# A change to a kernel

A Trainium2 kernel in raw Bass. Each change is traced through the code before it is run; then its result is given, and at the end why.

## The inputs

From the reference program:

~~~python
kernel_name = 'mk_decoder_postln_d4_seqx_r8_5ed7bc'
~~~

The reference program's inputs, by name, type and shape:

~~~text
x: float32 [16, 256, 128]
ctx_1024: float32 [16, 64, 128]
mask_BxS2_bk0: bool [16, 64]
mask_BxS_bk0: bool [16, 256]
mask_Bx1x1xS2_ff0: float32 [16, 1, 1, 64]
L0_attn_W_f: float32 [128, 128]
L0_attn_b_f: float32 [128]
L0_attn_W_i: float32 [128, 128]
L0_attn_b_i: float32 [128]
L0_attn_W_h: float32 [128, 128]
L0_attn_b_h: float32 [128]
L0_xattn_Wq: float32 [128, 128]
L0_xattn_Wkv: float32 [256, 128]
L0_xattn_Wout: float32 [128, 128]
L0_xattn_bout: float32 [128]
L0_ffn_clip_x: float32 [1]
L0_ffn_clip_down: float32 [1]
L0_ffn_w_gate: float32 [352, 128]
L0_ffn_w_up: float32 [352, 128]
L0_ffn_w_down: float32 [128, 352]
L1_attn_Wq: float32 [128, 128]
L1_attn_bq: float32 [128]
L1_attn_Wk: float32 [128, 128]
L1_attn_bk: float32 [128]
L1_attn_Wv: float32 [128, 128]
L1_attn_bv: float32 [128]
L1_attn_Wo: float32 [128, 128]
L1_attn_bo: float32 [128]
L1_xattn_Wq: float32 [128, 1024]
L1_xattn_Wkv: float32 [128, 2048]
L1_xattn_Wout: float32 [1024, 128]
L1_xattn_bout: float32 [128]
L1_ffn_gate_w: float32 [8, 128]
L1_ffn_ln_w: float32 [128]
L1_ffn_ln_b: float32 [128]
L1_ffn_fc1s: float32 [8, 512, 128]
L1_ffn_b1s: float32 [8, 512]
L1_ffn_fc2s: float32 [8, 128, 512]
L1_ffn_b2s: float32 [8, 128]
L2_attn_in_proj: float32 [128, 64]
L2_attn_out_proj: float32 [64, 128]
L2_attn_frequencies: float32 [64]
L2_attn_decays: float32 [64]
L2_attn_ss_W: float32 [128, 128]
L2_attn_ss_b: float32 [128]
L2_attn_gate_W: float32 [128, 128]
L2_attn_gate_b: float32 [128]
L2_attn_fin_W: float32 [128, 128]
L2_attn_fin_b: float32 [128]
L2_xattn_Wq: float32 [128, 128]
L2_xattn_bq: float32 [128]
L2_xattn_Wk: float32 [128, 128]
L2_xattn_bk: float32 [128]
L2_xattn_Wv: float32 [128, 128]
L2_xattn_bv: float32 [128]
L2_xattn_Wo: float32 [128, 128]
L2_xattn_bo: float32 [128]
L2_ffn_rhs: float32 [128, 128]
L3_attn_Wq: float32 [128, 128]
L3_attn_bq: float32 [128]
L3_attn_Wk: float32 [128, 128]
L3_attn_bk: float32 [128]
L3_attn_Wv: float32 [128, 256]
L3_attn_bv: float32 [256]
L3_attn_Wg: float32 [128, 256]
L3_attn_bg: float32 [256]
L3_attn_Wo: float32 [256, 128]
L3_attn_bo: float32 [128]
L3_xattn_cq_w: float32 [128, 128]
L3_xattn_cq_b: float32 [128]
L3_xattn_ck_w: float32 [128, 128]
L3_xattn_ck_b: float32 [128]
L3_xattn_cv_w: float32 [128, 128]
L3_xattn_cv_b: float32 [128]
L3_xattn_co_w: float32 [128, 128]
L3_xattn_co_b: float32 [128]
L3_xattn_co_g: float32 [128]
L3_xattn_co_be: float32 [128]
L3_xattn_sq_w: float32 [128, 128]
L3_xattn_sq_b: float32 [128]
L3_xattn_sk_w: float32 [128, 128]
L3_xattn_sk_b: float32 [128]
L3_xattn_sv_w: float32 [128, 128]
L3_xattn_sv_b: float32 [128]
L3_xattn_so_w: float32 [128, 128]
L3_xattn_so_b: float32 [128]
L3_xattn_so_g: float32 [128]
L3_xattn_so_be: float32 [128]
L3_xattn_fi_w: float32 [128, 512]
L3_xattn_fi_b: float32 [512]
L3_xattn_fo_w: float32 [512, 128]
L3_xattn_fo_b: float32 [128]
L3_xattn_fo_g: float32 [128]
L3_xattn_fo_be: float32 [128]
L3_ffn_w1_w: float32 [512, 128]
L3_ffn_w1_s: float32 [512]
L3_ffn_w2_w: float32 [512, 128]
L3_ffn_w2_s: float32 [512]
L3_ffn_h1_w: float32 [512, 512]
L3_ffn_h1_s: float32 [512]
L3_ffn_h2_w: float32 [512, 512]
L3_ffn_h2_s: float32 [512]
L3_ffn_w3_w: float32 [128, 512]
L3_ffn_w3_s: float32 [128]
~~~

## The kernel

This version passes the check below. Parts that the changes do not touch are left out, as marked.

~~~python
from contextlib import ExitStack
import numpy as np
import concourse.bass as bass
from concourse import mybir
ALU = mybir.AluOpType
ACT = mybir.ActivationFunctionType
AX = mybir.AxisListType.X
F32 = mybir.dt.float32
BF16 = mybir.dt.bfloat16
U32 = mybir.dt.uint32
I32 = mybir.dt.int32
U8 = mybir.dt.uint8
P = 128
B, S, D = 16, 256, 128
KV = 64
H, DK = 16, 8
TOK = B * S
G = 2
T = G * S
NT = T // P
ITERS = B // G
# ... lines 22 to 26 left out
class Signals:
    def __init__(self, ctx, nc, name, **steps):
        self.name, self.sem, self.place, self.total, self.next = name, {}, {}, {}, {}
        for engine, names in steps.items():
            names = names.split()
            self.sem[engine] = ctx.enter_context(nc.semaphore(f"{name}_{engine}"))
# ... lines 33 to 35 left out
    def up(self, engine, step):
        assert self.place[engine, step] == self.next[engine], (self.name, engine, step)
        self.next[engine] = (self.next[engine] + 1) % self.total[engine]
        return self.sem[engine], 1
    def done(self, engine, step, n):
        return self.sem[engine], n * self.total[engine] + self.place[engine, step] + 1
# ... lines 42 to 59 left out
COLUMNS = ["ss_b", "gate_b", "fin_b", "l2x_bq", "l2x_bk", "l2x_bv", "l2x_bo", "ret_bq", "ret_bk", "ret_bqs", "ret_bks", "ret_bg0", "ret_bg1", "ret_bo",
# ... lines 61 to 73 left out
CH = 3
QG = 2 * CH + 1
TINY = 1e-30
class WeightQuant:
    def __init__(self, ctx, nc, mem, natural, scales):
        self.mem, self.natural, self.scales = mem, natural, scales
        self.sig = Signals(ctx, nc, "weights", dve="max min max_d min_d amax scale inv norm norm_d magic whole",
                           pe="first second", act="copy0 copy1 copy2")
    def dve(self, dve):
        m, sg, nat, sc = self.mem, self.sig, self.natural, self.scales
# ... lines 84 to 104 left out
        m, sg = self.mem, self.sig
# ... lines 106 to 114 left out
        m, sg = self.mem, self.sig
# ... lines 116 to 122 left out
class GlobalScale:
    def __init__(self, ctx, nc, name, buf, clip):
        self.buf, self.clip = buf, clip
        self.sig = Signals(ctx, nc, name, dve="max min amax product scale inv", pool="all", act="sigmoid")
    def act(self, act):
        act.activation(self.buf[:, 3:4], self.clip, ACT.Sigmoid).then_inc(*self.sig.up("act", "sigmoid"))
    def pool(self, pool):
        b = self.buf
        pool.wait_ge(*self.sig.done("dve", "amax", 0))
        pool.partition_all_reduce(b[:, 2:3], b[:, 0:1], P, bass.bass_isa.ReduceOp.max)\
            .then_inc(*self.sig.up("pool", "all"))
    def dve(self, dve, source, negated=False):
        b, sg = self.buf, self.sig
        first, second = source if negated else (source, source)
# ... lines 137 to 155 left out
class QuantUp:
    def __init__(self, ctx, nc, mem, xscale, wscales):
        self.mem, self.xscale, self.wscales = mem, xscale, wscales
        self.setup = Signals(ctx, nc, "up_setup", dve="scales run negative")
        self.sig = Signals(ctx, nc, "up", pe="p0 p1 p2", act="s0 s1 s2 save",
                           dve="q1 q2 q3 u0 n0 u1 n1 u2 n2")
# ... lines 162 to 174 left out
        m, sg = self.mem, self.sig
# ... lines 176 to 192 left out
        m, sg = self.mem, self.sig
# ... lines 194 to 200 left out
        m, sg = self.mem, self.sig
# ... lines 202 to 208 left out
class QuantDown:
    def __init__(self, ctx, nc, mem, hscale, wscales):
        self.mem, self.hscale, self.wscales = mem, hscale, wscales
        self.setup = Signals(ctx, nc, "down_setup", dve="scale")
# ... lines 213 to 225 left out
FC = FF // P
class Choice:
    CHUNKS = 4
    def __init__(self, ctx, nc, mem, probs, tri, bits, iota, token, block):
# ... lines 230 to 249 left out
        bank = m.Z[:, 0:n]
# ... lines 251 to 263 left out
        for it in range(BITS):
# ... lines 265 to 281 left out
        before, total, scan, out = (x.rearrange("p (t e) -> p t e", e=EXPERTS) for x in work)
# ... lines 283 to 363 left out
        for it in range(BITS):
# ... lines 365 to 392 left out
class Experts:
    ROW = D + EXPERTS
    BUFFERS = 3
    def __init__(self, ctx, nc, mem, w1, b1, w2, b2, gain, shift, rows, total):
# ... lines 397 to 475 left out
    def act(self, act):
# ... lines 477 to 483 left out
        def gelu(e):
            if e >= 2:
                act.wait_ge(*rs.done("pe", "o", e - 2))
            for c in range(FC):
                act.wait_ge(*hd.done("pe", f"h{c}", e))
                act.activation(self.hidden(e, c), m.S[c // 2][:, c % 2, :], ACT.Gelu_apprx_tanh,
                               bias=self.b1[:, e * FC + c:e * FC + c + 1]).then_inc(*hd.up("act", f"g{c}"))
# ... lines 491 to 493 left out
    def dve(self, dve):
        m, tk, rs = self.mem, self.take, self.res
        def moments(e):
# ... lines 497 to 534 left out
PAD = P + S
class LongKernel:
    def __init__(self, ctx, nc, mem, w, stored):
        self.mem, self.w, self.stored = mem, w, stored
        self.sig = Signals(ctx, nc, "long_kernel", pe="k", act="decay rate env sin",
                           dve="freq arg turns turns2 r1 r2 r3 abs quarter modes prod zero k")
    def act(self, act):
        w, m, sg = self.w, self.mem, self.sig
# ... lines 543 to 549 left out
    def dve(self, dve):
        w, m, sg = self.w, self.mem, self.sig
        arg, turns = m.mode_arg[:, :], m.mode_turns[:, :]
# ... lines 553 to 575 left out
    def pe(self, pe):
        m, sg = self.mem, self.sig
        pe.wait_ge(*sg.done("dve", "prod", 0))
        pe.matmul(m.Z[:, 0:S], m.mode_prod[:, :], m.mode_arg[:, :], start=True, stop=True).then_inc(*sg.up("pe", "k"))
# ... lines 580 to 582 left out
CHUNK = 8
ROUNDS = D // CHUNK // 2
class Convolution:
    def __init__(self, ctx, nc, mem):
        self.mem = mem
        self.toeplitz = [ctx.enter_context(nc.semaphore(f"toeplitz{i}")) for i in range(2)]
        self.sig = Signals(ctx, nc, "conv", pe="c0 c1", act="out0_0 out0_1 out1_0 out1_1")
    def sync(self, sp, it, source, i):
        first = (it * 2 + i) * CHUNK * PAD
        rows = bass.AP(source.tensor, first + 1, [[1, P], [PAD, CHUNK], [1, S]])
        sp.dma_start(self.mem.toeplitz[i], rows).then_inc(self.toeplitz[i], 16)
    def pe(self, pe, it):
        m = self.mem
        x = m.x_tok.rearrange("p (b f d) -> p f d b", f=2, d=D)
        for i in range(2):
            pe.wait_ge(self.toeplitz[i], it * 16 + 16)
            out = m.S[i][:, 0, :]
            for ch in range(CHUNK):
                col = ch * B
# ... lines 602 to 609 left out
    def act(self, act, it):
        m = self.mem
        out = m.conv_tok.rearrange("p (b f d) -> p f d b", f=2, d=D)
        for i in range(2):
            act.wait_ge(*self.sig.done("pe", f"c{i}", it))
            for f in range(2):
                h = it * (2 * CHUNK) + i * CHUNK
                act.activation(out[:, f, bass.ds(h, CHUNK), :], m.S[i][:, 0, f * 128:f * 128 + CHUNK * B]
                               .rearrange("p (c b) -> p c b", b=B), ACT.Copy).then_inc(*self.sig.up("act", f"out{i}_{f}"))
SPARE = {0: 16, 1: 16, 2: 0, 3: 0}
SPARE_PAIR = {0: 16, 1: 17, 2: 0, 3: 1}
LAG = 3
def weave(ahead, behind, ticks, lag=LAG):
    for _ in range(lag):
        next(ahead)
    done, counts = object(), [lag, 0]
    live = [(1, behind), (0, ahead)]
    while live:
        for pair in list(live):
            if next(pair[1], done) is done:
                live.remove(pair)
            else:
# ... lines 632 to 637 stand in the diff
        self.sem = {engine: ctx.enter_context(nc.semaphore(f"{name}_{engine}")) for engine in engines}
        self.total, self.next = dict.fromkeys(engines, 0), dict.fromkeys(engines, 0)
class Section:
    def __init__(self, clock, **steps):
        self.clock, self.place = clock, {}
        for engine, names in steps.items():
            for step in names.split():
                self.place[engine, step] = clock.total[engine]
                clock.total[engine] += 1
    def up(self, engine, step):
        clock = self.clock
        assert self.place[engine, step] == clock.next[engine], (engine, step)
        clock.next[engine] = (clock.next[engine] + 1) % clock.total[engine]
        return clock.sem[engine], 1
    def done(self, engine, step, it):
        return self.clock.sem[engine], it * self.clock.total[engine] + self.place[engine, step] + 1
def each(count, *names):
    return " ".join(f"{name}{i}" for i in range(count) for name in names)
def idle(ticks):
    for _ in range(ticks):
        yield
# ... lines 659 to 664 left out
class LaneNorm:
    def __init__(self, clock, lane, biased=None):
        self.lane, self.biased = lane, biased
        self.sig = Section(clock, dve=tile_steps("stats", "aggr", "scaled"), pool="eps rstd", pe="first_features features",
                           act="first_out out" + " biased" * (biased is not None))
        self.halves = [("first_", slice(0, T // 2), range(0, NT // 2)), ("", slice(T // 2, T), range(NT // 2, NT))]
# ... lines 671 to 673 left out
        m, sg = self.lane, self.sig
# ... lines 675 to 688 left out
        m, sg = self.lane, self.sig
# ... lines 690 to 695 left out
        m, sg = self.lane, self.sig
        yield
        for (half, _, tiles), bank in zip(self.halves, (0, 1)):
# ... lines 699 to 704 left out
        m, sg = self.lane, self.sig
        out = m.xf[:, :] if out is None else out
        yield
        for (half, cols, _), bank in zip(self.halves, (0, 1)):
# ... lines 709 to 718 left out
class ExpertSum:
    def __init__(self, clock, lane):
        self.lane = lane
        self.sig = Section(clock, pool="xf", pe="z")
        self.loaded = clock.loaded
# ... lines 724 to 726 left out
    def pool(self, pool, x):
        pool.tensor_copy(self.lane.xf[:, :], x).then_inc(*self.sig.up("pool", "xf"))
        yield
    def pe(self, pe, n):
        m, sg = self.lane, self.sig
# ... lines 732 to 739 left out
    def z_ready(self, n):
        return self.sig.done("pe", "z", n)
class LaneReversal:
    def __init__(self, clock, lane, reverse):
        self.lane, self.reverse = lane, reverse
        self.sig = Section(clock, pe="turned", act="stored")
    def pe(self, pe, n, xs_ready):
        pe.wait_ge(*xs_ready)
        pe.matmul(self.lane.bank[:, 2, :], self.reverse, self.lane.xs[:, :, :].rearrange("p t d -> p (t d)"), start=True, stop=True)\
          .then_inc(*self.sig.up("pe", "turned"))
        yield
    def act(self, act, n, tokens):
        act.wait_ge(*self.sig.done("pe", "turned", n))
        act.activation(tokens, self.lane.bank[:, 2, :], ACT.Copy).then_inc(*self.sig.up("act", "stored"))
        yield
# ... lines 755 to 772 stand in the diff
            mm = pe.matmul(m.bank[:, 0, :], m.whole[0:r, QG + c, :], m.whole_h[0:r, c, :], start=(c == 0), stop=(c == CH - 1))
        mm.then_inc(*sg.up("pe", "product"))
# ... lines 775 to 792 stand in the diff
                                      "dil_part0_", "dil_part1_", "dil_part2_", "dil_part3_"))
    def local_keys(self, b, g):
        return self.lane.segkeys[:, b * SEGS + g, :]
    def peaks(self, pe, step):
        m = self.lane
        for p in range(2):
# ... lines 799 to 805 stand in the diff
        pe.matmul(bank[:, 0, :], w["q"], m.xf[:, :], start=True, stop=True).then_inc(*sg.up("pe", "q"))
        pe.matmul(bank[:, 1, :], w["k"], m.xf[:, :], start=True, stop=True).then_inc(*sg.up("pe", "k"))
# ... lines 808 to 817 left out
        mm.then_inc(*sg.up("pe", "vd"))
        yield
        for b in range(G):
            if b:
                pe.wait_ge(*sg.done("dve", f"norm{b - 1}", n))
            else:
                pe.wait_ge(*sg.done("act", "v1", n))
                pe.wait_ge(*sg.done("dve", f"vd{G - 1}", n))
# ... lines 826 to 865 left out
        for b in range(G):
# ... lines 867 to 888 left out
            pe.wait_ge(*sg.done("act", f"dil_exp{b}", n))
# ... lines 890 to 897 left out
            for i in range(2):
                out = bank[:, 0, i * P:(i + 1) * P]
                pe.matmul(out, m.heads[:, 2 * b + i, :], m.ident, start=True, stop=False)
                for g in range(SEGS):
# ... lines 902 to 908 stand in the diff
        m, sg = self.lane, self.sig
        bank = m.bank
        wide = bank[:, :, :].rearrange("p r c -> p (r c)")
        act.wait_ge(*sg.done("pe", "q", n))
        act.activation(m.qf[:, :], bank[:, 0, :], ACT.Identity, bias=self.bq).then_inc(*sg.up("act", "q"))
        act.wait_ge(*sg.done("pe", "v", n))
        for j in range(2):
# ... lines 916 to 921 stand in the diff
            act.wait_ge(*sg.done("pe", f"turned{b}", n))
            act.activation(m.weights, wide, ACT.Exp, scale=DK ** -0.5).then_inc(*sg.up("act", f"exp{b}"))
            yield
            act.wait_ge(*sg.done("pe", f"out{b}", n))
            act.activation(m.outT, bank[:, 0, :], ACT.Copy).then_inc(*sg.up("act", f"copied{b}"))
            yield from idle(2)
        for b in range(G):
            yield from idle(2)
            act.wait_ge(*sg.done("pe", f"dil_turned{b}", n))
            act.activation(m.weights, wide, ACT.Exp, scale=DK ** -0.5).then_inc(*sg.up("act", f"dil_exp{b}"))
            yield from idle(2)
            act.wait_ge(*sg.done("pe", f"dil_sum{b}", n))
            for i, (name, segs) in enumerate((("end", slice(0, SEGS, SEGS - 1)), ("middle", slice(1, SEGS - 1)))):
                act.activation(m.af[:, b * S:(b + 1) * S].rearrange("p (g k) -> p g k", k=SEG)[:, segs, :],
                               bank[:, 0, 0:S].rearrange("p (g k) -> p g k", k=SEG)[:, segs, :],
                               ACT.Identity, bias=self.bv2[:, i:i + 1]).then_inc(*sg.up("act", f"{name}{b}"))
# ... lines 938 to 944 left out
    def dve(self, dve, n):
        m, sg = self.lane, self.sig
        bank = m.bank
# ... lines 948 to 984 left out
        for b in range(G):
# ... lines 986 to 1001 left out
            dve.tensor_tensor(m.dil_recip, m.dil_recip, self.neighbours, ALU.mult).then_inc(*sg.up("dve", f"dil_weight{b}"))
            dve.wait_ge(*sg.done("dve", f"dil_weight{b}", n))
            for r in range(4):
                out = m.parts[:, r // 2, :, r % 2 * 64:(r % 2 + 1) * 64].rearrange("p g (h e) -> p h g e", e=DK)
                dve.tensor_tensor(out, sums[:, r, :, 0:DK].rearrange("p (h g) e -> p h g e", g=SEGS),
                                  recip[:, r, :].rearrange("p (h g) -> p h g", g=SEGS).unsqueeze(3).broadcast_to([P, 8, SEGS, DK]),
                                  ALU.mult).then_inc(*sg.up("dve", f"dil_part{r}_{b}"))
            yield from idle(2)
    TICKS = 1 + 10 * G
    def z_ready(self, n):
        return self.sig.done("pe", "z", n)
class LaneWide:
    def __init__(self, clock, lane, w, bias):
        self.lane, self.w, self.bias = lane, w, bias
# ... lines 1016 to 1047 stand in the diff
        pe.wait_ge(*sg.done("pool", "ctx", n))
        for kind, at, first in (("k", 0, 0), ("v", PAIRS * P, 2)):
            for half in range(2):
                pe.wait_ge(*sg.done("act" if half == 0 else "dve", f"q{4 + first + half}", n))
# ... lines 1052 to 1057 left out
        for b in range(G):
            if b == 0:
                pe.wait_ge(*sg.done("act", "v1", n))
# ... lines 1061 to 1088 left out
        for u in range(NT):
# ... lines 1090 to 1105 left out
            mm.then_inc(*sg.up("pe", f"out{u}"))
            if u + 2 < NT:
# ... lines 1108 to 1118 stand in the diff
            if p % 4 == 2:
                yield
# ... lines 1121 to 1130 left out
        def exp(u):
            act.wait_ge(*sg.done("dve", f"sub{u}", n))
            act.activation(m.prob[u % 2], m.prob[u % 2], ACT.Exp, scale=self.scale).then_inc(*sg.up("act", f"exp{u}"))
# ... lines 1134 to 1145 left out
        m, sg = self.lane, self.sig
        bank = m.bank
# ... lines 1148 to 1191 left out
    def z_ready(self, n):
        return self.sig.done("pe", f"out{NT - 1}", n)
class LaneGate:
    def __init__(self, clock, lane, w):
        self.lane, self.w = lane, w
        self.sig = Section(clock, pe="logits", dve="max sub sum recip prob", act="exp", pool="gates save")
# ... lines 1198 to 1207 left out
    def act(self, act, n):
        m, sg = self.lane, self.sig
        act.wait_ge(*sg.done("dve", "sub", n))
        act.activation(m.gate[:, :], m.gate[:, :], ACT.Exp).then_inc(*sg.up("act", "exp"))
        yield
    def dve(self, dve, n):
        m, sg = self.lane, self.sig
# ... lines 1215 to 1228 left out
        m, sg = self.lane, self.sig
# ... lines 1230 to 1236 left out
class GatedConvolution:
    def __init__(self, clock, lane, w, cols):
        self.lane, self.w, self.cols = lane, w, cols
        self.sig = Section(clock, pool="conv", pe="tokens gate ss z", act="af gate ss biased", dve="product")
    def pool(self, pool, n, conv):
        m, sg = self.lane, self.sig
        pool.tensor_copy(m.heads[:, :, :].rearrange("p t d -> p (t d)"), conv).then_inc(*sg.up("pool", "conv"))
        yield
    def pe(self, pe, n, x_ready):
        m, sg, w = self.lane, self.sig, self.w
# ... lines 1247 to 1259 left out
        m, sg = self.lane, self.sig
# ... lines 1261 to 1267 left out
    def dve(self, dve, n):
        m, sg = self.lane, self.sig
        yield
        dve.wait_ge(*sg.done("act", "ss", n))
        dve.tensor_tensor(m.work[2], m.work[0], m.work[1], ALU.mult).then_inc(*sg.up("dve", "product"))
    def z_ready(self, n):
        return self.sig.done("pe", "z", n)
class LaneCross:
    TICKS = 5 * G + 2
    def __init__(self, clock, lane):
        self.lane = lane
        self.sig = Section(clock, pool="blank", pe="q k v " + each(G, "scores", "peaks", "turned", "out", "back") + " z_tokens z",
                           act="q " + each(G, "exp", "copied") + " af",
                           dve="keys0 keys1 keys2 keys3 " + each(G, "v") + " "
                               + each(G, "max0_", "max1_", "query0_", "query1_", "recip", "norm"))
    def pe(self, pe, n, w, x_ready, ctx_ready, biased_ready, mask=False):
        m, sg = self.lane, self.sig
        bank = m.bank
# ... lines 1286 to 1346 left out
    def act(self, act, n, bq, bv, mask=False):
        m, sg = self.lane, self.sig
# ... lines 1349 to 1367 left out
    def pool(self, pool, n, free):
        m = self.lane
        pool.wait_ge(*free)
        m.carry(pool)
        pool.memset(m.peaks_all, 0.0).then_inc(*self.sig.up("pool", "blank"))
        yield from idle(self.TICKS)
    def dve(self, dve, n, key_bias):
        m, sg = self.lane, self.sig
        bank = m.bank
# ... lines 1377 to 1412 left out
    def z_ready(self, n):
        return self.sig.done("pe", "z", n)
class LaneRecurrent:
    TICKS = 4
    def __init__(self, clock, lane, w, cols):
        self.lane, self.w, self.cols = lane, w, cols
        self.sig = Section(clock, pe="f i h z", act="abs_f abs_i exp_f exp_i log_f log_i gate_f gate_i sig_h",
                           dve="min_f min_i sp_f sp_i diff min_h g u input " + each(G, "scan"))
    def pe(self, pe, n, x_ready):
        m, sg = self.lane, self.sig
# ... lines 1423 to 1430 left out
        m, sg = self.lane, self.sig
# ... lines 1432 to 1449 left out
        m, sg = self.lane, self.sig
# ... lines 1451 to 1478 left out
    def z_ready(self, n):
        return self.sig.done("pe", "z", n)
class TokenQuant:
    def __init__(self, clock, lane, row):
        self.lane, self.row = lane, row
        self.sig = Section(clock, pe="x product z", act="x",
                           dve="max min amax scale inv norm magic whole " + tile_steps("tok"))
    def dve(self, dve, n, xs_ready):
        m, sg, q = self.lane, self.sig, self.lane.token_scale
# ... lines 1488 to 1512 left out
        m, sg = self.lane, self.sig
# ... lines 1514 to 1532 left out
    def act(self, act, n):
        m, sg = self.lane, self.sig
        act.wait_ge(*sg.done("pe", "x", n))
        act.activation(m.whole_x[:, :], m.bank[:, 0, :], ACT.Copy).then_inc(*sg.up("act", "x"))
        yield from idle(2)
    def z_ready(self, n):
        return self.sig.done("pe", "z", n)
HV = 2 * DK
class Retention:
    TICKS = 2 + 3 * NT + 1
    def __init__(self, clock, lane, w, cols, v_bias):
        self.lane, self.w, self.cols, self.v_bias = lane, w, cols, v_bias
# ... lines 1545 to 1551 left out
        self.sig = Section(clock, pe="q qs k ks v g kt state " + each(NT, "scores", "out", "back") + " turned z",
                           act="v0 v1 g0 g1 kt" + act + f" root{last}", pool="v0 v1",
                           dve="cos_q sin_q q cos_k sin_k k " + tile_steps("masked_q") + " state" + dve
                               + f" var{last} total{last} recip{last} norm{last} c0 c1")
    def pe(self, pe, n, x_ready, biased_ready):
        m, sg, w = self.lane, self.sig, self.w
        bank = m.bank
# ... lines 1559 to 1623 left out
        m, sg = self.lane, self.sig
        bank = m.bank
# ... lines 1626 to 1653 left out
    def pool(self, pool, n):
        m, sg = self.lane, self.sig
        bias = self.v_bias.rearrange("p (h e) -> p h e", e=HV).unsqueeze(1).broadcast_to([P, 2, H, HV])
# ... lines 1657 to 1663 left out
        m, sg = self.lane, self.sig
# ... lines 1665 to 1741 left out
    def z_ready(self, n):
        return self.sig.done("pe", "z", n)
class SelfLayer:
    ORDER = [(b, j) for b in range(G) for j in (0, 2, 1, 3)]
    TICKS = 1 + 5 * len(ORDER) + 1
    def __init__(self, clock, lane, w, cols):
        self.lane, self.w, self.cols = lane, w, cols
        units = len(self.ORDER)
        self.sig = Section(clock, pe="k q v " + each(units, "scores", "row", "turned", "out", "back") + " z_tokens z",
                           act="k q v " + each(units, "exp", "copied") + " af", pool="blank",
                           dve="keys0 keys2 keys1 keys3 " + each(units, "max", "query", "recip", "norm"))
# ... lines 1753 to 1866 left out
    def z_ready(self, n):
        return self.sig.done("pe", "z", n)
class FeedForward:
    def __init__(self, clock, lane, w1, b1, w2):
        self.lane, self.w1, self.b1, self.w2 = lane, w1, b1, w2
        self.sig = Section(clock, pe="h0 h1 h2 h3 z", act="g0 g1 g2 g3")
# ... lines 1873 to 1889 left out
    def z_ready(self, n):
        return self.sig.done("pe", "z", n)
class SumLayer:
    def __init__(self, clock, lane):
        self.lane = lane
        self.sig = Section(clock, pe="z")
    def pe(self, pe, n, x_ready, xo_ready):
        m = self.lane
        pe.wait_ge(*x_ready)
        pe.wait_ge(*xo_ready)
        summed(pe, m.bank[:, 3, :], ((m.xf, m.ident), (m.xo, m.ident))).then_inc(*self.sig.up("pe", "z"))
    def z_ready(self, n):
        return self.sig.done("pe", "z", n)
class TernaryLayer:
    TICKS = 6
    def __init__(self, clock, lane, w, scale):
        self.lane, self.w, self.scale = lane, w, scale
        self.sig = Section(clock, pe="up0 up1 up2 up3 a0 a1 a2 a3 b0 b1 b2 b3 z",
                           act="silu0 silu1 silu2 silu3 a0 a1 a2 a3 b0 b1 b2 b3", dve="up0 up1 up2 up3")
# ... lines 1909 to 1961 left out
    def z_ready(self, n):
        return self.sig.done("pe", "z", n)
class Memory:
    pass
def decoder(nc, dram, out):
    with ExitStack() as ctx:
        m = Memory()
        def sb(name, shape, dt=F32):
            return ctx.enter_context(nc.sbuf_tensor(name, shape, dt))
        def sem(name):
            return ctx.enter_context(nc.semaphore(name))
# ... lines 1973 to 1982 left out
        col = {name: cols[:, i:i + 1] for i, name in enumerate(COLUMNS)}
# ... lines 1984 to 1997 left out
        weights = sb("weights", [P, 4, 1024])
        turned_out, smalls = sb("outT", [P, 512]), sb("smalls", [P, 256])
# ... lines 2000 to 2035 left out
        bv2 = sb("bv2", [P, 2])
# ... lines 2037 to 2085 left out
        def carry(pool):
            turn[0] = (turn[0] + 1) % 8
            pool.tensor_tensor(m.carrier["pool"][:, turn[0]:turn[0] + 1], m.eps4[:, 0:1], m.eps4[:, 0:1], ALU.add)
# ... lines 2089 to 2160 left out
        near, far = Memory(), Memory()
        for i, lane in enumerate((near, far)):
            lane.bank, lane.ident, lane.half2, lane.eps4, lane.minus_half = m.banks[i], m.ident, m.half2, m.eps4, m.minus_half
            lane.carry, lane.carry_product, lane.whole, lane.whole_h, lane.downscale = carry, carry_product, m.whole, m.whole_h, m.downscale[:, 0:1]
# ... lines 2165 to 2171 stand in the diff
        near.query, near.outT = spread[:, 2048:2560].rearrange("p (a q) -> p a q", a=2), spread[:, 2560:3072]
        near.parts = spread[:, 2048:3072].rearrange("p (i g d) -> p i g d", i=2, g=SEGS)
        near.peaks_all = spread[:, 3072:3584]
        near.peaks = near.peaks_all.rearrange("p (a i c) -> p a i c", a=2, i=2)
        near.dilvals = packs["wC"][:, 0:G * 8 * LaneSegment.BLOCK].rearrange("p (b c) -> p b c", b=G)
# ... lines 2177 to 2182 stand in the diff
        far.moments, far.rstd = smalls[:, 220:228].rearrange("p (t s) -> p t s", t=NT), smalls[:, 228:232]
        far.smax, far.rsum, far.carrier = smalls[:, 164:180], smalls[:, 180:196], smalls[:, 232:233]
        far.prob, far.probT = [weights[:, 2 + i, :] for i in range(2)], [spread[:, 3584:4096], m.states[:, :]]
        far.wide_q, far.wide_o = m.wide_q, m.wide_o
        far.wide_k = m.gates[:, 0:4, :].rearrange("p a t -> p (a t)").rearrange("p (c b j k) -> p c b j k", b=G, j=2, k=KV)
        far.wide_v = m.gates[:, 4:6, :].rearrange("p a (c k) -> p (a c) k", k=P)
        far.ctxd = m.ctxd[:, :, :, :].rearrange("p b i k -> p (b i k)")[:, 0:G * KV]
# ... lines 2190 to 2195 stand in the diff
        for lane in lanes:
            lane.reteps, lane.retvar, lane.retrstd = halves(lane, 64, H), halves(lane, 96, H), halves(lane, 128, H)
# ... lines 2198 to 2204 left out
        masks_loaded = sem("masks_loaded")
# ... lines 2206 to 2208 left out
        hscale = GlobalScale(ctx, nc, "hscale", hbuf, col["clip_h"])
# ... lines 2210 to 2244 left out
        def lane_pool(pool, i, it):
            g, lane = part[i], lanes[i]
            at = bass.ds(it * 2 * T + i * T, T)
            words = bass.ds(it * 2 * G * KV + i * G * KV, G * KV)
# ... lines 2249 to 2276 left out
        def lane_pe(pe, i, it):
# ... lines 2278 to 2280 left out
            def biased(k):
# ... lines 2282 to 2338 left out
        first = []
# ... lines 2340 to 2347 left out
        def first_pool(pool, i, it):
            g, lane = first[i], starts[i]
            words = bass.ds(it * 2 * G * KV + i * G * KV, G * KV)
# ... lines 2351 to 2375 left out
        def first_dve(dve, i, it):
            g = first[i]
            yield from g.recurrent.dve(dve, it)
            yield from idle(i * LAG)
# ... lines 2380 to 2432 stand in the diff
            yield from far_wide.dve(dve, it)
# ... lines 2434 to 2445 stand in the diff
            g, clock = Memory(), Clock(ctx, nc, f"end{i}")
            ends.append(g)
            clock.loaded = sem(f"end{i}_loaded")
            g.sum, g.norm, g.turn = ExpertSum(clock, lane), LaneNorm(clock, lane), LaneReversal(clock, lane, w["reverse"])
# ... lines 2450 to 2464 left out
        def end_dve(dve, i, it):
            yield
# ... lines 2467 to 2473 stand in the diff
        @block.sync
        def _(sp):
            sp.dma_start(packs["wA"][:, :], dram["wA"]).then_inc(loaded["wA"], 16)
            sp.dma_start(packs["wX"], dram["wX"]).then_inc(loaded["wX"], 16)
            sp.dma_start(m.x_all[:, :], dram["xT"]).then_inc(loaded["x"], 16)
            sp.dma_start(cols[:, :], dram["cols"]).then_inc(loaded["cols"], 16)
            sp.dma_start(mode_pack, dram["modes"]).then_inc(loaded["modes"], 16)
            sp.dma_start(m.ctx_all[:, :], dram["ctxT"]).then_inc(loaded["ctx"], 16)
# ... lines 2482 to 2484 left out
            for g in first:
                sp.wait_ge(*g.norm[1].sig.done("act", "out", ITERS // 2 - 1))
            sp.dma_start(packs["wY"], dram["wY"]).then_inc(saved, 16)
            def load_masks(it):
                source = dram["masks"].tensor
                sp.dma_start(far.mask_raw[:, 0:T], bass.AP(source, it * T, [[TOK + CTX, 1], [1, T]])).then_inc(masks_loaded, 16)
                sp.dma_start(far.mask_raw[:, T:], bass.AP(source, it * G * KV + TOK, [[TOK + CTX, 1], [1, G * KV]]))\
                  .then_inc(masks_loaded, 16)
            def store_rows(it):
                sp.wait_ge(*far_norm.sig.done("dve", f"scaled{NT - 1}", it))
# ... lines 2495 to 2531 left out
            for g in part:
                sp.wait_ge(*g.norm[NG - 1].sig.done("act", "out", ITERS // 2 - 1))
            sp.dma_start(out, m.x_all[:, :]).then_inc(stored, 16)
            sp.wait_ge(stored, 16)
        @block.gpsimd
        def _(pool):
            pool.memset(m.minus_half[:, :], -0.5).then_inc(*const.up("pool", "minus_half"))
            pool.memset(m.eps4[:, :], EPS).then_inc(*const.up("pool", "eps4"))
            pool.wait_ge(*const.done("pool", "eps4", 0))
# ... lines 2541 to 2548 left out
            pool.memset(far.qmask, 1.0).then_inc(*const.up("pool", "qones"))
            pool.memset(far.kmask, -far.big).then_inc(*const.up("pool", "kones"))
            for g in range(G * SEGS):
# ... lines 2552 to 2558 stand in the diff
                weave(end_pool(pool, 0, it), end_pool(pool, 1, it), end_ticks, 1)
            pool.wait_ge(*conv.sig.done("act", "out1_1", ROUNDS - 1))
# ... lines 2561 to 2566 left out
        def _(pe):
# ... lines 2568 to 2572 left out
            for g in first:
                pe.wait_ge(*g.norm[1].sig.done("act", "out", ITERS // 2 - 1))
            quant.pe(pe)
# ... lines 2576 to 2582 stand in the diff
            experts.pe(pe)
            with pe.Fori(0, ITERS // 2) as it:
                weave(end_pe(pe, 0, it), end_pe(pe, 1, it), end_ticks, 1)
            for g in ends:
                pe.wait_ge(*g.turn.sig.done("act", "stored", ITERS // 2 - 1))
# ... lines 2588 to 2597 left out
        def _(act):
# ... lines 2599 to 2604 left out
            xscale.act(act)
            hscale.act(act)
            act.wait_ge(*up.setup.done("dve", "negative", 0))
# ... lines 2608 to 2614 stand in the diff
            with act.Fori(0, ROUNDS) as it:
                conv.act(act, it)
            act.wait_ge(loaded["wG"], 16)
# ... lines 2618 to 2620 left out
        def _(dve):
# ... lines 2622 to 2639 left out
            dve.tensor_scalar(bv2[:, 1:2], col["l1_bv"], 1.75, None, ALU.mult).then_inc(*const.up("dve", "bv_mid"))
            quant.dve(dve)
            for g in first:
                dve.wait_ge(*g.norm[1].sig.done("act", "out", ITERS // 2 - 1))
# ... lines 2644 to 2647 left out
            dve.wait_ge(*up.sig.done("dve", "n2", ITERS - 1))
            hscale.dve(dve, (m.hmax[:, 0:CH], m.hmax[:, CH:]), negated=True)
            down.dve_setup(dve)
            dve.wait_ge(*up.sig.done("act", "save", ITERS - 1))
            dve.wait_ge(*const.done("pool", f"seg{G * SEGS - 1}", 0))
            dve.wait_ge(saved, 16)
            dve.memset(near.peaks_all, 0.0).then_inc(*const.up("dve", "peaks"))
# ... lines 2655 to 2658 left out
                                     op0=ALU.mult, op1=ALU.subtract).then_inc(*const.up("dve", "dil_bias"))
            for b in range(G):
# ... lines 2661 to 2667 stand in the diff
            experts.dve(dve)
            with dve.Fori(0, ITERS // 2) as it:
                weave(end_dve(dve, 0, it), end_dve(dve, 1, it), end_ticks, 1)
# ... lines 2671 to 2678 left out
            for before, part, step, rest in (("mask", mask_parts[0], "high", "rest"),
# ... lines 2680 to 2683 left out
                if rest:
                    dve.wait_ge(*ready_g.done("dve", step, 0))
                    dve.tensor_tensor(m.ctxmask, m.ctxmask, part, ALU.subtract).then_inc(*ready_g.up("dve", rest))
# ... lines 2687 to 2820 left out
~~~

## The check

Each version is built for the chip and then run in the instruction-level simulator with its race detector on. The run must end, and the outputs must be finite and agree with the reference within bounds. A version can fail by a data race, a semaphore race, a deadlock, NaN or inf, wrong values, a read of memory that it has not written, or a refusal by the build. The simulator fills memory that was never written with NaN and refuses most reads of bytes that still belong to an earlier tile.

## Change 1, to the kernel above

~~~diff
--- before.py
+++ after.py
@@ -632,6 +632,14 @@
                 counts[pair[0]] += 1
     ticks.append(tuple(counts))
     assert len(set(ticks)) == 1, ticks
+MIDDLE = "nf" * 24
+MIDDLE_ALONE = "nnnnf" * 6
+def turns(near, far, order):
+    for who in order:
+        next(near if who == "n" else far, None)
+    for rest in (near, far):
+        for _ in rest:
+            pass
 class Clock:
     def __init__(self, ctx, nc, name):
         engines = ("pe", "act", "dve", "pool")
@@ -755,18 +763,22 @@
 class LaneDown:
     def __init__(self, clock, lane, hscale):
         self.lane, self.hscale = lane, hscale
-        self.sig = Section(clock, dve="q1 q2 q3 resid", pe="product z")
+        self.sig = Section(clock, pool="x", dve="q1 q2 q3 resid", pe="product z")
+    def pool(self, pool, n, x):
+        pool.tensor_copy(self.lane.sum, x).then_inc(*self.sig.up("pool", "x"))
+        yield from idle(3)
     def dve(self, dve, n, h):
         m, sg = self.lane, self.sig
         quantise(dve, sg, n, h, m.quant_work, m.whole_h[:, :, :], self.hscale.buf[:, 5:6])
         yield
+        dve.wait_ge(*sg.done("pool", "x", n))
         dve.wait_ge(*sg.done("pe", "product", n))
-        dve.scalar_tensor_tensor(out=m.resid[:, :], in0=m.bank[:, 0, :], scalar=m.downscale, in1=m.xf[:, :],
+        dve.scalar_tensor_tensor(out=m.sum, in0=m.bank[:, 0, :], scalar=m.downscale, in1=m.sum,
                                  op0=ALU.mult, op1=ALU.add).then_inc(*sg.up("dve", "resid"))
-        yield
-    def pe(self, pe, n, x_ready):
-        m, sg = self.lane, self.sig
-        pe.wait_ge(*x_ready)
+        yield from idle(2)
+    def pe(self, pe, n):
+        m, sg = self.lane, self.sig
+        yield
         pe.wait_ge(*sg.done("dve", "q3", n))
         for c in range(CH):
             r = min(P, INNER - c * P)
@@ -775,18 +787,18 @@
         yield
         pe.wait_ge(*sg.done("dve", "resid", n))
         for i in range(NT):
-            mm = pe.transpose(m.bank[:, 3, i * P:(i + 1) * P], m.resid[:, i * P:(i + 1) * P], m.ident)
+            mm = pe.transpose(m.bank[:, 3, i * P:(i + 1) * P], m.sum[:, i * P:(i + 1) * P], m.ident)
         mm.then_inc(*sg.up("pe", "z"))
         yield
     def z_ready(self, n):
         return self.sig.done("pe", "z", n)
 class LaneSegment:
     BLOCK = 2 * SEGS * (DK + 1)
-    def __init__(self, clock, lane, w, bq, bv2, neighbours):
-        self.lane, self.w, self.bq, self.bv2, self.neighbours = lane, w, bq, bv2, neighbours
+    def __init__(self, clock, lane, w, bq, bv2, bo, neighbours):
+        self.lane, self.w, self.bq, self.bv2, self.bo, self.neighbours = lane, w, bq, bv2, bo, neighbours
         self.sig = Section(clock, pe="q k v vd " + each(G, "scores", "peaks", "turned", "out", "back") + " "
                                      + each(G, "dil_scores", "dil_peaks", "dil_turned", "dil_out", "dil_sum") + " z",
-                           act="q v0 v1 " + each(G, "exp", "copied") + " " + each(G, "dil_exp", "end", "middle"),
+                           act="q v0 v1 biased " + each(G, "exp", "copied") + " " + each(G, "dil_exp", "end", "middle"),
                            dve="keys0 keys1 keys2 keys3 dil0 dil1 dil2 dil3 vd0 vd1 "
                                + each(G, "max0_", "max1_", "query0_", "query1_", "recip", "norm") + " "
                                + each(G, "dil_max0_", "dil_max1_", "dil_query0_", "dil_query1_", "dil_recip", "dil_weight",
@@ -799,7 +811,7 @@
             for i in range(2):
                 mm = pe.transpose(m.bank[:, 0, (2 * p + i) * P:(2 * p + i + 1) * P], m.peaks[:, p, i, :], m.ident)
         mm.then_inc(*self.sig.up("pe", step))
-    def pe(self, pe, n, x_ready, biased_ready):
+    def pe(self, pe, n, x_ready):
         m, sg, w = self.lane, self.sig, self.w
         bank = m.bank
         pe.wait_ge(*x_ready)
@@ -902,7 +914,6 @@
                     mm = pe.matmul(out, m.parts[:, i, g, :], m.ident, start=False, stop=(g == SEGS - 1))
             mm.then_inc(*sg.up("pe", f"dil_sum{b}"))
             yield
-        pe.wait_ge(*biased_ready)
         pe.wait_ge(*sg.done("act", f"middle{G - 1}", n))
         summed(pe, bank[:, 3, :], ((m.resid, m.ident), (m.af, w["o"]))).then_inc(*sg.up("pe", "z"))
     def act(self, act, n):
@@ -916,6 +927,7 @@
             rows = slice(SEG * j, SEG * j + SEG)
             act.activation(m.segvals[rows, :, :].rearrange("p g (c j e) -> p g c j e", j=2, e=9)[:, :, :, j, 0:8],
                            bank[rows, 2, :].rearrange("p (g c e) -> p g c e", c=8, e=8), ACT.Copy).then_inc(*sg.up("act", f"v{j}"))
+        act.activation(m.resid[:, :], m.xf[:, :], ACT.Identity, bias=self.bo).then_inc(*sg.up("act", "biased"))
         yield
         for b in range(G):
             yield from idle(2)
@@ -1016,32 +1028,29 @@
         self.scale = (2 * KV // 2) ** -0.5
         units = " ".join(f"max{u} sub{u} sum{u} recip{u} mul{u}" for u in range(NT))
         order = "max0 sub0 " + " ".join(f"sum{u} recip{u} mul{u}" + (f" max{u + 1} sub{u + 1}" if u + 1 < NT else "") for u in range(NT))
-        self.sig = Section(clock, pool="xf ctx qmask kmask",
+        self.sig = Section(clock, pool="ctx qmask kmask",
                            pe="q0 q1 q2 q3 q4 q5 q6 q7 k0 k1 v0 v1 w0 w1 scores0 scores1 "
                               + " ".join(f"first{u} second{u} out{u}" + (f" scores{u + 2}" if u + 2 < NT else "") for u in range(NT)),
                            act="biased q0 q2 q4 q6 v0 v1 w00 w01 exp0 "
                                + " ".join(f"copy0_{u} copy1_{u}" + (f" exp{u + 1}" if u + 1 < NT else "") for u in range(NT)),
                            dve="q1 q3 q5 q7 k00 k01 k10 k11 w10 w11 " + order)
     TICKS = 5 + 2 * NT + 1
-    def pool(self, pool, n, x, x_ready, words, mask_words, mask_ready):
-        m, sg = self.lane, self.sig
-        pool.wait_ge(*x_ready)
-        m.carry(pool)
-        pool.tensor_copy(m.xf[:, :], x).then_inc(*sg.up("pool", "xf"))
+    def pool(self, pool, n, words, mask_words, mask_ready):
+        m, sg = self.lane, self.sig
         pool.tensor_copy(m.ctxd, words).then_inc(*sg.up("pool", "ctx"))
         pool.wait_ge(*mask_ready)
         m.carry(pool)
         pool.tensor_copy(m.qmask[0:1, :], mask_words[:, 0:T]).then_inc(*sg.up("pool", "qmask"))
         pool.tensor_scalar(m.kmask[0:1, :], mask_words[:, T:], m.big, None, ALU.mult).then_inc(*sg.up("pool", "kmask"))
         yield from idle(self.TICKS)
-    def pe(self, pe, n):
+    def pe(self, pe, n, x_ready):
         m, sg, w = self.lane, self.sig, self.w
         bank = m.bank
-        pe.wait_ge(*sg.done("pool", "xf", n))
+        pe.wait_ge(*x_ready)
         for p in range(PAIRS):
             if p >= 4:
                 pe.wait_ge(*sg.done("act" if p % 2 == 0 else "dve", f"q{p - 4}", n))
-            pe.matmul(bank[:, p % 4, :], w["q"][:, p * P:(p + 1) * P], m.xf[:, :], start=True, stop=True)\
+            pe.matmul(bank[:, p % 4, :], w["q"][:, p * P:(p + 1) * P], m.x, start=True, stop=True)\
               .then_inc(*sg.up("pe", f"q{p}"))
             if p % 4 == 3:
                 yield
@@ -1108,11 +1117,11 @@
                 pe.wait_ge(*sg.done("dve", f"sub{u + 1}", n))
                 scores(u + 2)
             yield
-    def act(self, act, n):
+    def act(self, act, n, x_ready):
         m, sg = self.lane, self.sig
         bank = m.bank
-        act.wait_ge(*sg.done("pool", "xf", n))
-        act.activation(m.resid[:, :], m.xf[:, :], ACT.Identity, bias=self.bias).then_inc(*sg.up("act", "biased"))
+        act.wait_ge(*x_ready)
+        act.activation(m.resid[:, :], m.x, ACT.Identity, bias=self.bias).then_inc(*sg.up("act", "biased"))
         for p in range(0, PAIRS, 2):
             act.wait_ge(*sg.done("pe", f"q{p}", n))
             act.activation(m.wide_q[:, p, :], bank[:, p % 4, :], ACT.Copy).then_inc(*sg.up("act", f"q{p}"))
@@ -2165,7 +2174,6 @@
         near.xf, near.xs, near.resid, near.qf, near.af, near.heads = m.xf, m.xs, m.resid, m.qf, m.af, m.heads
         near.stats, near.moments, near.rstd, near.carrier = m.stats, m.moments, m.rstd[:, :], smalls[:, 162:163]
         near.weights = weights[:, 0:2, :].rearrange("p a c -> p (a c)")
-        near.quant_work = near.weights[:, 0:CH * T].rearrange("p (c t) -> p c t", t=T)
         near.segkeys = m.keys[:, :, :].rearrange("p b c -> p (b c)").rearrange("p (g c) -> p g c", g=G * SEGS)
         near.segflat, near.segvals = m.segflat, m.segflat[:, 0:G * SEGS * 144].rearrange("p (g c) -> p g c", c=144)
         near.dilkeys = spread[:, 1536:2048].rearrange("p (b c) -> p b c", b=G)
@@ -2177,6 +2185,7 @@
         near.small, near.dil_recip = smalls[:, 0:32], smalls[:, 32:160]
         near.head4, near.pair2, near.dil_pair2, near.mask8 = w["head4y"], w["pair2y"], w["pair2_dil"], w["mask8"]
         near.local_bias, near.dil_bias = biases[:, 0:4], biases[:, 4:].rearrange("p (j g k) -> p j g k", j=4, k=NEAR)
+        near.xn = far.x = m.big[:, 1, 0:T]
         far.xf, xs, far.resid = (spread[:, i * T:(i + 1) * T] for i in range(3))
         far.xs = xs.rearrange("p (t d) -> p t d", d=P)
         far.stats = smalls[:, 196:220].rearrange("p (t s) -> p t s", t=NT)
@@ -2190,6 +2199,12 @@
         spare_vals = m.vals[:, :, :].rearrange("p b c -> p (b c)")
         far.mask_raw, far.qmask, far.kmask = spare_vals[0:1, 0:160].bitcast(U8), spare_vals[0:2, 160:416].bitcast(BF16), m.kmask_g[:, :]
         far.gate, far.gsmall, far.big = m.gate, m.gsmall, 2.0 ** 100
+        lead = Memory()
+        lead.bank, lead.ident, lead.eps4, lead.minus_half, lead.carry = far.bank, m.ident, m.eps4, m.minus_half, carry
+        lead.whole, lead.whole_h, lead.downscale, lead.sum = m.whole, m.whole_h, m.downscale[:, 0:1], turned_out[:, :]
+        lead.quant_work = weights[:, 2:4, :].rearrange("p a c -> p (a c)")[:, 0:CH * T].rearrange("p (c t) -> p c t", t=T)
+        lead.xf, lead.xs = near.xf, m.big[:, 0, 0:T].rearrange("p (t d) -> p t d", d=P)
+        lead.stats, lead.moments, lead.rstd, lead.carrier = far.stats, far.moments, far.rstd, far.carrier
         def halves(lane, start, width, source=None):
             source = lane.smalls if source is None else source
             return lambda i: source[:, start + i % 2 * width:start + (i % 2 + 1) * width]
@@ -2380,53 +2395,57 @@
             yield from g.norm[0].dve(dve, it, g.recurrent.z_ready(it))
             yield from g.cross.dve(dve, it, start_bias)
             yield from g.norm[1].dve(dve, it, g.cross.z_ready(it))
+        clock = Clock(ctx, nc, "lead")
+        lead_down = LaneDown(clock, lead, hscale)
+        lead_norm = LaneNorm(clock, lead)
         clock = Clock(ctx, nc, "near")
-        near_group = Section(clock, pool="xf")
-        near_down = LaneDown(clock, near, hscale)
-        near_norm = [LaneNorm(clock, near, col["l1_bo"])]
-        near_segment = LaneSegment(clock, near, {k: w[f"l1_w{k}"] for k in "qkvo"}, col["l1_bq"], bv2, w["neighbours"])
-        near_norm.append(LaneNorm(clock, near))
+        near_segment = LaneSegment(clock, near, {k: w[f"l1_w{k}"] for k in "qkvo"}, col["l1_bq"], bv2, col["l1_bo"], w["neighbours"])
+        near_norm = LaneNorm(clock, near)
         clock = Clock(ctx, nc, "far")
         far_wide = LaneWide(clock, far, {"q": w["l1x_wq"], "kv": w["l1x_wkv"], "o": w["l1x_wo"]}, col["l1x_bo"])
         far_norm = LaneNorm(clock, far)
         far_gate = LaneGate(clock, far, w["gate_w"])
+        def lead_pool(pool, it):
+            yield from lead_down.pool(pool, it, group(m.x_all, it))
+            yield from lead_norm.pool(pool, it)
+        def lead_pe(pe, it):
+            yield from lead_down.pe(pe, it)
+            yield from lead_norm.pe(pe, it)
+        def lead_act(act, it):
+            yield from idle(3)
+            if not isinstance(it, int):
+                act.wait_ge(*near_segment.sig.done("pe", "vd", it - 1))
+                act.wait_ge(*near_segment.sig.done("act", "biased", it - 1))
+            yield from lead_norm.act(act, it)
+        def lead_dve(dve, it):
+            yield from lead_down.dve(dve, it, m.big[:, :, bass.ds(it * T, T)])
+            yield from lead_norm.dve(dve, it, lead_down.z_ready(it))
         def near_pool(pool, it):
-            if not isinstance(it, int):
-                pool.wait_ge(*far_wide.sig.done("pool", "xf", it - 1))
-                m.carry(pool)
-            pool.tensor_copy(near.xf[:, :], group(m.x_all, it)).then_inc(*near_group.up("pool", "xf"))
-            yield from idle(2)
-            yield from near_norm[0].pool(pool, it)
             yield from idle(LaneSegment.TICKS)
-            yield from near_norm[1].pool(pool, it)
+            yield from near_norm.pool(pool, it)
         def near_pe(pe, it):
-            first = near_norm[0].sig
-            yield from near_down.pe(pe, it, near_group.done("pool", "xf", it))
-            yield from near_norm[0].pe(pe, it)
-            yield from near_segment.pe(pe, it, first.done("act", "out", it), first.done("act", "biased", it))
-            yield from near_norm[1].pe(pe, it)
+            yield from near_segment.pe(pe, it, lead_norm.sig.done("act", "out", it))
+            yield from near_norm.pe(pe, it)
         def near_act(act, it):
-            yield from idle(2)
-            yield from near_norm[0].act(act, it)
             yield from near_segment.act(act, it)
-            yield from near_norm[1].act(act, it)
+            if not isinstance(it, int) or it:
+                act.wait_ge(*far_wide.sig.done("pe", "q7", it - 1))
+                act.wait_ge(*far_wide.sig.done("act", "biased", it - 1))
+            yield from near_norm.act(act, it, out=near.xn)
         def near_dve(dve, it):
-            yield from near_down.dve(dve, it, m.big[:, :, bass.ds(it * T, T)])
-            yield from near_norm[0].dve(dve, it, near_down.z_ready(it))
             yield from near_segment.dve(dve, it)
-            yield from near_norm[1].dve(dve, it, near_segment.z_ready(it))
+            yield from near_norm.dve(dve, it, near_segment.z_ready(it))
         def far_pool(pool, it):
-            yield from far_wide.pool(pool, it, near.xf[:, :], near_norm[1].sig.done("act", "out", it),
-                                     m.ctx_all[:, bass.ds(it * G * KV, G * KV)], far.mask_raw, (masks_loaded, it * 32 + 32))
+            yield from far_wide.pool(pool, it, m.ctx_all[:, bass.ds(it * G * KV, G * KV)], far.mask_raw, (masks_loaded, it * 32 + 32))
             yield from far_norm.pool(pool, it)
             yield from far_gate.pool(pool, it, far_norm.sig.done("act", "out", it), group(m.x_all, it),
                                      gates_all[:, bass.ds(it * NT * EXPERTS, NT * EXPERTS)])
         def far_pe(pe, it):
-            yield from far_wide.pe(pe, it)
+            yield from far_wide.pe(pe, it, near_norm.sig.done("act", "out", it))
             yield from far_norm.pe(pe, it)
             yield from far_gate.pe(pe, it, far_norm.sig.done("act", "out", it))
         def far_act(act, it):
-            yield from far_wide.act(act, it)
+            yield from far_wide.act(act, it, near_norm.sig.done("act", "out", it))
             yield from far_norm.act(act, it)
             yield from far_gate.act(act, it)
         def far_dve(dve, it):
@@ -2434,12 +2453,18 @@
             dve.wait_ge(saved, it * 48 + 16)
             yield from far_norm.dve(dve, it, far_wide.z_ready(it))
             yield from far_gate.dve(dve, it)
-        def near_and_far(engine, ahead, behind):
-            for _ in ahead(engine, 0):
+        def both(first, second):
+            yield from first
+            yield
+            yield from second
+        def middle(engine, lead, near, far):
+            for _ in lead(engine, 0):
                 pass
-            with engine.Fori(1, ITERS) as it:
-                weave(ahead(engine, it), behind(engine, it - 1), middle_ticks, 0)
-            for _ in behind(engine, ITERS - 1):
+            turns(near(engine, 0), lead(engine, 1), MIDDLE_ALONE)
+            with engine.Fori(1, ITERS - 1) as it:
+                turns(near(engine, it), both(far(engine, it - 1), lead(engine, it + 1)), MIDDLE)
+            turns(near(engine, ITERS - 1), far(engine, ITERS - 2), MIDDLE)
+            for _ in far(engine, ITERS - 1):
                 pass
         ends = []
         for i, lane in enumerate(lanes):
@@ -2467,7 +2492,7 @@
             yield from ends[i].norm.dve(dve, it, ends[i].sum.z_ready(it))
             dve.wait_ge(*ends[i].turn.sig.done("pe", "turned", it))
             yield
-        ticks, end_ticks, first_ticks, middle_ticks = [], [], [], []
+        ticks, end_ticks, first_ticks = [], [], []
         def group(buffer, it):
             return buffer[:, bass.ds(it * T, T)]
         block = ctx.enter_context(nc.Block())
@@ -2552,7 +2577,7 @@
                 pool.tensor_copy(near.segvals[:, g, :].rearrange("p (c j e) -> p c j e", j=2, e=9)[:, :, :, 8],
                                  m.half2.unsqueeze(1).broadcast_to([P, 8, 2])).then_inc(*const.up("pool", f"seg{g}"))
             pool.wait_ge(*const.done("pool", f"seg{G * SEGS - 1}", 0))
-            near_and_far(pool, near_pool, far_pool)
+            middle(pool, lead_pool, near_pool, far_pool)
             experts.pool(pool, choice.rank.done("dve", "slots", 0), (saved, 16 + 48 * ITERS))
             pool.wait_ge(experts.added, 16 * NT * EXPERTS)
             with pool.Fori(0, ITERS // 2) as it:
@@ -2576,7 +2601,7 @@
             pe.wait_ge(*quant.sig.done("act", "copy2", 0))
             with pe.Fori(0, ITERS) as it:
                 up.pe(pe, it)
-            near_and_far(pe, near_pe, far_pe)
+            middle(pe, lead_pe, near_pe, far_pe)
             choice.pe(pe)
             pe.wait_ge(loaded["wE"], 16)
             pe.wait_ge(loaded["b2"], 16)
@@ -2608,7 +2633,7 @@
             with act.Fori(0, ITERS) as it:
                 up.act(act, it, m.big[:, :, bass.ds(it * T, T)])
             act.wait_ge(*const.done("pool", f"seg{G * SEGS - 1}", 0))
-            near_and_far(act, near_act, far_act)
+            middle(act, lead_act, near_act, far_act)
             experts.act(act)
             with act.Fori(0, ITERS // 2) as it:
                 weave(end_act(act, 0, it), end_act(act, 1, it), end_ticks, 1)
@@ -2661,7 +2686,7 @@
                 dve.tensor_copy(near.dilvals[:, b, :].rearrange("p (c g e) -> p c g e", g=2 * SEGS, e=DK + 1)[:, :, :, DK],
                                 w["mask8"].unsqueeze(1).broadcast_to([P, 8, 2 * SEGS])).then_inc(*const.up("dve", f"dil_ones{b}"))
             dve.wait_ge(*const.done("dve", "dil_ones1", 0))
-            near_and_far(dve, near_dve, far_dve)
+            middle(dve, lead_dve, near_dve, far_dve)
             dve.wait_ge(loaded["wD"], 16)
             dve.wait_ge(*far_gate.sig.done("pool", "save", ITERS - 1))
             choice.dve(dve)
~~~

### Trace

1. Hunks in order.
- `MIDDLE`, `MIDDLE_ALONE`, `turns`: a fixed interleaving per engine, then `near` drained, then the other.
- `LaneDown`: pool step `x` copies into `m.sum`; the residual is added in place; the PE entry wait is removed and ticks become 3.
- `LaneSegment`: gains `bo` and act step `biased` into `m.resid`; `biased_ready` is dropped.
- `LaneWide`: pool `xf` is gone; PE and ACT read `m.x` behind `x_ready`.
- Memory: `near.quant_work` is removed; `near.xn = far.x = m.big[:, 1, 0:T]`; `lead` takes the far bank, `turned_out`, `weights[:, 2:4]`, `near.xf`, `m.big[:, 0, 0:T]` and far's stats.
- Clocks: a new `lead` clock (4 semaphores); the near clock loses a norm and the down step.
- `middle` replaces `near_and_far` on four engines; `middle_ticks` goes away.

2. Trip counts. ITERS = 16/2 = 8. Lead runs 0, then 1, then it+1 for it = 1..6, giving 2..7. Near runs 0, 1..6, 7. Far runs it-1 = 0..5, then 6, then 7. Each runs 0..7 once in order, so `it * total + place + 1` matches. The `up` asserts: lead pool emits x, then norm steps; lead DVE emits q1 q2 q3 resid, then norm; near ACT emits q v0 v1 biased exp0 copied0, matching the Section string. Far's pool starts with ctx qmask kmask, also matching.

3. Ticks of `LaneDown`. Pool: 3 idles. DVE: one yield and two idles. PE: three yields. ACT: `idle(3)`. All have 3. PE product sits at tick 1 and needs q3 of DVE tick 0; resid at DVE tick 1 needs product; the transpose at PE tick 2 needs resid. Every wait points to an earlier point, so no cycle arises inside lead. Pool x precedes resid at tick 0.

4. Do near and far/lead waits form a cycle through engine queues? near_act's norm waits on far `q7` and far `biased` of it-1. These are at far's early ticks, while near's norm comes after 21 segment ticks. lead_act waits on near `vd` and `biased` of its own it-1, at near's first tick; lead follows the whole of far. With the n/f alternation identical on the engines, both waits name work placed earlier. For `near(0)` the test `not isinstance(it, int) or it` is false, so no wait for an absent far. For near(7) it is true and names far(6), emitted in the same `turns`. No deadlock.

5. `lead_act` guards with `if not isinstance(it, int)`. For `lead(1)` the argument is the int 1, so the wait on near(0)'s vd is skipped, yet `lead_norm.act` writes near.xf, which near(0)'s q, k, v, vd matmuls read. Is this a race? `MIDDLE_ALONE` gives four near steps per lead step. Lead steps 1 to 3 are idle, step 4 meets the norm's opening `yield`, step 5 is the earliest write. By then 20 near steps are emitted. Near ACT has one yield, then 5 per batch: after 11 it is past exp0, copied0, exp1, copied1. Those waited on `turned0`, `out0` and later PE counts of the same near semaphore, all placed after `vd`. The skill's TensorE page states that matmuls complete in program order, so vd has read xf. `biased` is ACT's own read, ahead of `exp0`, which PE waited for before `out0`, so ACT's wait on `out0` covers it too. In the loop the explicit waits cover it.

6. New `biased` in the segment reads `m.xf` on ACT just after the v copies. ACT wrote xf itself in lead; is that read after write waited for? ACT waits on PE `q`, and near PE waited on `lead_norm ... "out"`. Ordered through PE. PE z dropped `biased_ready`, but waits on `middle1`, a later count on the same ACT semaphore. Overwriting resid next round: near_norm's out in between waited on features that follow z.

7. `lead.sum`: pool's copy for lead it+1 overwrites it while PE transposes of lead it read it? Lead pool has in between run the norm's eps/rstd, which depend on DVE stats, which wait on `z_ready`. The body of LaneNorm.pool is left out, but its rstd must follow the moments. Resid in place, `out=m.sum, in1=m.sum`, is elementwise with one PSUM input, `m.bank[:, 0, :]`, legal on VectorE.

8. `lead.quant_work` is `weights[:, 2:4]`, the same bytes as far.prob. CH*T = 1536 of 2048 columns, in bounds. On DVE, lead's quantise follows far_norm's DVE, which waited on `out3`, the last matmul of `far_wide`; prob is finished with. The next far's `sub` is again DVE, after DVE waited on lead's `product`, which PE issued behind `q3`. Stats, moments and rstd are shared in the same far-then-lead sequence: DVE's scaled steps have waited for pool rstd before new stats are written.

9. `m.big`. Group 0's columns 0:T are read by lead(0)'s quantise; lead.xs then overwrites chunk 0 in the same DVE stream after product was waited for. Chunk 1 is written by ACT's near_norm(0), which follows lead(0)'s output through near's PE. Later leads read columns from T on. xs rewritten at it+1: DVE waited on product(it+1), behind features(it) on PE. xn rewritten by near(it): guarded by far `q7` and `biased` of it-1, its only shown readers. The dtype of m.big is in left-out lines.

10. Far bank shared by lead. Lead's product writes row 0 after q3, and q3 follows far gate's DVE. Do far(it)'s q0 and q1 overwrite rows 0 and 1 while ACT still reads lead(it+1)'s features? far PE waits only on near_norm out(it), which ACT can issue before lead's out. But in the next `turns`, step "n" first emits near PE's wait on `lead_norm ... "out"` for it+1, before far's q0 on PE. That closes it.

11. The removed pool `xf` in LaneWide also carried an order: it was issued after far_gate.pool(it-1), which saw the gate's DVE finish. In the loop lead's q3 replaces it. Between far(6) and far(7) there is no lead. Could q0..q3 of far(7) overwrite logits that DVE has not read? far(7) waits on near_norm out(7). On ACT, far(6) reaches the gate's Exp after 14 wide ticks and one norm; near(7) reaches its out after 21 ticks and the same norm. So Exp, which waits on DVE `sub`, precedes out(7) on the FIFO queue. `max` and `sub` come first in the gate's order, the later steps work from `m.gate`. Ordered, provided the left-out gate lines read PSUM only there.

12. far.xf: pool gate save(6) reads it, ACT far out(7) rewrites it. Out(7) needs features(7), scaled(7), pool rstd(7), which sits after save(6). The same chain covers m.gate. m.ctxd is rewritten by pool after rstd of the previous far, itself after z. Fine.

13. First use of `turned_out` by pool at lead(0): any earlier users are in left-out lines. The pool's own earlier norm work follows the cross lane's matmuls; whether the up phase touches it is not shown. Attributes given to lead (eps4, minus_half, carry, carrier, ident) look like what a norm needs; the body is left out. Four more semaphores against the 256 on the core, of which some are reserved, cannot be totalled.

14. Weighing: no printed line yields a fault. The riskiest access is lead(1)'s unguarded write of near.xf, closed by ACT's earlier waits on `turned0` and `out0` under `"nnnnf" * 6`; next is far(7)'s bank reuse, closed by Exp's wait on `sub`. Remaining doubt lies in the hidden use of `turned_out` and the semaphore total. The forecast is a pass.

Verdict before the run: it passes the check (chance of passing: 80 in 100).

### Result

The version failed with a data race.

~~~text
PsumBankConflict: PSUM bank conflict (core 0): PE WRITE(banks0) and the earlier Activation READ(banks0) both use PSUM bank 0, partitions 0-31, and nothing orders them: the earlier instruction is Activation instruction #220 and engine PE is only synchronized with Activation instructions through #219.
Prior Instruction I-6165 : ACT Activation wait:S[near_pe]>=26 out=[dt.float32@big_set+4096:[[12288, 128], [1, 256]]] in=[dt.float32@banks0_set:[[2048, 128], [1, 256]], 0, 1, 0] func=ActivationFunctionType.Copy  update:S[near_act]++1
Current Instruction I-1714 :  PE Matmult wait:S[lead_act]>=R[PE_tmp_1711] out=[dt.float32@banks0_set:[[2048, 128], [1, 512]]] in=[dt.float32@xf_set:[[512, 128], [1, 512]], dt.float32@wC_set+1408:[[6024, 128], [1, 128]]] start_tensor_calc=True stop_tensor_calc=True tile_size=(128, 128) tile_position=(0, 0)  update:S[near_pe]++1
~~~

## Trying a fix

The message pairs ACT instruction #220, I-6165, which waits for near_pe at 26 and copies columns 0:256 of banks0 to `m.big` chunk 1, with PE I-1714, which waits only on lead_act. These are `near_norm.act` writing `near.xn` for near(0), and the `q` matmul of near(1). PE knows ACT only through #219. The old entry wait named `near_norm[0]`, on ACT's queue behind the previous round's norm. Change 1 passes `lead_norm` instead, and lead(1) shares a `turns` with near(0), so its `out` can precede near(0)'s. A repair can order near's `out` of it-1 before near's first matmul. Waiting in `near_pe` does so for every round, whatever the interleaving, and also covers `k`. Far's bank reuse already has lead's and the gate's waits.

~~~diff
--- before.py
+++ after.py
@@ -2425,4 +2425,6 @@
             yield from near_norm.pool(pool, it)
         def near_pe(pe, it):
+            if not isinstance(it, int) or it:
+                pe.wait_ge(*near_norm.sig.done("act", "out", it - 1))
             yield from near_segment.pe(pe, it, lead_norm.sig.done("act", "out", it))
             yield from near_norm.pe(pe, it)
~~~

The count for `out` of it-1 covers both half reads, since `first_out` precedes it on ACT. near(0) skips the wait; the loop and near(7) take it. ACT places the awaited copy in the previous `turns`, and its waits on far's `q7` and `biased` name work placed there too, so no cycle should arise. No semaphore or memory is added. The main risk is another loop-only race that the early stop hid, particularly far(7)'s bank reuse. Chance of passing: 82 in 100.

The patched version passed the check.

The run confirms that ordering near's `out` of it-1 before `q` clears the conflict, and no second fault showed; the patched version was not run on a chip. The patch cures the fault and keeps the whole change. The try's remark on far's bank rests, for far(7), on `Exp` preceding near's `out` on ACT and on left-out gate lines. far(7) is emitted after the loop, so its bank reuse could not be a loop-only race, as the try called it.

## Why change 1 failed

The Trainium skill's PSUM page gives the rule: a TensorE write and a ScalarE read at once in one bank and quadrant collide, so one has to be ordered behind the other.

Before the change, near's first write of the bank was the product in `LaneDown`. It was ordered by a chain that the change deleted: near's `out` of it-1, then `pool.wait_ge(*x_ready)` and the `xf` copy in `LaneWide`, the wait in `near_pool`, `near_group`'s `xf`, and `pe.wait_ge(*x_ready)` in `LaneDown`.

If the two accesses overlap on a chip, they can raise the collision error and the copy can return wrong features; the version was not run there.

The trace in hindsight. No step visited near's bank from one trip to the next. Step 10 tested the bank that lead and far share, and used `lead_norm ... "out"` as the closing wait there. Step 6 likewise took that wait as near's gate, without asking what ACT still had to read from near's previous trip.

Steps 4 and 5 held the deciding numbers: lead(1)'s norm can write once 20 near steps are emitted, and near's norm starts only after the segment's 21 ticks. They should have raised the question whether lead's `out` comes first on ACT; the run shows that it does for lead(1) and near(0), so waiting for it there says nothing of near's `out`.

Step 11 noticed that "The removed pool `xf` in LaneWide also carried an order" but followed only its far side. The deleted `pool.wait_ge(*far_wide.sig.done("pool", "xf", it - 1))`, with the copy waiting on near's `out`, showed the lost near side. Step 14's "no printed line yields a fault" is therefore false.

The patched version adds only near's wait and passed, so the accesses that step 14 called riskiest raised no fault in this check.

To carry over. When a change deletes a step or a wait, list every engine pair that it ordered, including PSUM reuse by the next trip. Of ACT's own instructions, a wait on one stage's ACT step covers only that step and those issued before it, so count the interleaving.
